# A change to a kernel

A Trainium2 kernel in raw Bass. Each change is traced through the code before it is run; then its result is given, and at the end why.

## The inputs

From the reference program:

~~~python
kernel_name = 'mk_adaln_d1_jaxref_r4_f7cf9a'
~~~

The reference program's inputs, by name, type and shape:

~~~text
L0_attn_x: float32 [4, 1024, 512]
L0_attn_ln1_g: float32 [512]
L0_attn_ln1_b: float32 [512]
L0_attn_ln2_g: float32 [512]
L0_attn_ln2_b: float32 [512]
L0_attn_tm_w: float32 [512]
L0_attn_tm_u: float32 [512]
L0_attn_tm_mu_r: float32 [512]
L0_attn_tm_mu_k: float32 [512]
L0_attn_tm_mu_v: float32 [512]
L0_attn_tm_Wr: float32 [512, 512]
L0_attn_tm_Wk: float32 [512, 512]
L0_attn_tm_Wv: float32 [512, 512]
L0_attn_tm_Wout: float32 [512, 512]
L0_attn_cm_mu_r: float32 [512]
L0_attn_cm_mu_k: float32 [512]
L0_attn_cm_Wr: float32 [512, 512]
L0_attn_cm_Wk: float32 [512, 512]
L0_attn_cm_Wv: float32 [512, 512]
L0_ffn_Wr: float32 [8, 512]
L0_ffn_Wg: float32 [8, 352, 512]
L0_ffn_Wu: float32 [8, 352, 512]
L0_ffn_Wd: float32 [8, 512, 352]
L0_ffn_Wsg: float32 [704, 512]
L0_ffn_Wsu: float32 [704, 512]
L0_ffn_Wsd: float32 [512, 704]
L0_c: float32 [4, 512]
L0_wmod: float32 [512, 3072]
~~~

## The kernel

This version passes the check below. Parts that the changes do not touch are left out, as marked.

~~~python
from contextlib import ExitStack
import concourse.bass as bass
from concourse import mybir
ALU = mybir.AluOpType
ACT = mybir.ActivationFunctionType
AX = mybir.AxisListType
F32 = mybir.dt.float32
F32R = mybir.dt.float32r
I32 = mybir.dt.int32
P = 128
D = 512
C = D // P
B, T = 4, 1024
N = B * T
# ... lines 15 to 20 stand in the diff
        self.sem = sem
# ... lines 22 to 27 stand in the diff
        self.p = offset % 2
        self.n = offset if pair is None else 2 * pair + offset
# ... lines 30 to 37 stand in the diff
    for t in range(-lead, low):
        body(Tile(None, t, count))
    with eng.Fori(0, (high - low) // 2) as k:
        for j in range(2):
            body(Tile(k, low + j, count))
    for t in range(high, count + lag):
        body(Tile(None, t, count))
def build(nc, io, out):
    x_d = io["x"].rearrange("b t d -> (b t) d")
    out_d = out.rearrange("b t d -> (b t) d")
    def scratch(name, shape, dt=F32):
        return nc.dram_tensor(name, shape, dt).ap()
    mod_d = scratch("mod_rows", [B, 6 * D])
    h_d = scratch("h_rows", [N, D])
    o_d = scratch("timemix_rows", [N, D])
# ... lines 53 to 58 stand in the diff
            return at.enter_context(nc.sbuf_tensor(name, shape, dt))
        def sem(name):
            return ctx.enter_context(nc.semaphore(name))
        def pair_of_sems(name):
            return [sem(f"{name}{p}") for p in range(2)]
        def steps(name, *names):
            return Steps(sem(name), *names)
        def flat(ap):
            return ap.rearrange("p a b -> p (a b)")
        psum = [ctx.enter_context(nc.psum_tensor(f"bank{i}", [P, D], F32)) for i in range(8)]
        ident = sb("ident", [P, P])
# ... lines 70 to 74 left out
        G1, B1, G2, B2, MUR, MUK, MUV, MUR2, MUK2 = range(9)
        logits = sb("logits", [P, NT, 8])
        wrt = sb("wrt", [P, C, 8])
# ... lines 78 to 91 stand in the diff
            mod1 = sb("mod1", [P, B, 2, D], at=a1)
            x_t = sb("x_t", [P, 2, D], at=a1)
            st1 = sb("st1", [P, 2, 6], at=a1)
# ... lines 95 to 121 left out
        with ExitStack() as a2:
# ... lines 123 to 143 left out
            x2r_t = sb("x2r_t", [P, 2, D], at=a2)
            xr_t = sb("xr_t", [P, 2, D], at=a2)
# ... lines 146 to 151 stand in the diff
        w_in = pair_of_sems("w_in")
        mod_out = sem("mod_out")
        mod1_in = sem("mod1_in")
        mod2_in = sem("mod2_in")
        x_in = pair_of_sems("x_in")
        h_out = pair_of_sems("h_out")
        o_out = pair_of_sems("o_out")
        h_in = pair_of_sems("h_in")
        o_in = pair_of_sems("o_in")
        x2_out = pair_of_sems("x2_out")
        x2_in = pair_of_sems("x2_in")
# ... lines 163 to 168 stand in the diff
        mod_mm = sem("mod_mm")
        mod_vec = sem("mod_vec")
# ... lines 171 to 173 left out
        ln_vec = steps("ln_vec", "x_stats", "x_moments", "xhat", "scaled", "h", "h_stats", "h_moments", "hhat")
# ... lines 175 to 194 left out
        post2_act = steps("post2_act", "sr2", "relu", "k2")
        tk_pe = steps("tk_pe", "turned", "cv")
        tk_act = steps("tk_act", "k2_hi")
        tk_vec = steps("tk_vec", "k2_lo")
        fin_vec = steps("fin_vec", "y", "gated", "stats", "moments", "xhat", "scaled", "h3")
        fin_pool = steps("fin_pool", "x3", "xres", "var", "rstd")
# ... lines 201 to 206 stand in the diff
            chunks = len(act_hi)
            for i in range(chunks):
                pe.matmul(acc, act_hi[i], w_hi[i], start=(i == 0), stop=False)
                pe.matmul(acc, act_hi[i], w_lo[i], start=False, stop=False)
                last = pe.matmul(acc, act_lo[i], w_hi[i], start=False, stop=(i == chunks - 1))
            return last
        def chunks_of(ap, n=C):
            return [ap[:, c, :] for c in range(n)]
        def turn(pe, bank, rows):
            for c in range(C):
                last = pe.transpose(bank[:, c * P:(c + 1) * P], rows[:, c * P:(c + 1) * P], ident[:])
            return last
        def bank_chunks(bank):
            return bank[:].rearrange("p (c t) -> p c t", c=C)
        PS_R, PS_K, PS_V, PS_O, PS_T1, PS_TR = psum[0:6]
        PS_R2, PS_K2, PS_CV, PS_T2, PS_TK, PS_T3, PS_LG = psum[0:7]
        def wait_a1(eng):
            for p in range(2):
                eng.wait_ge(h_out[p], 16 * (NT // 2))
# ... lines 226 to 241 stand in the diff
            names = ["ln1_g", "ln1_b", "ln2_g", "ln2_b", "mu_r", "mu_k", "mu_v", "mu_r2", "mu_k2"]
            sp.dma_start(cT[:], io["cT"].rearrange("(c p) b -> p c b", p=P)).then_inc(wmod_in, 16)
            for c in range(C):
                sp.dma_start(wmod[:, c, :], io["wmod"].rearrange("(c p) n -> p c n", p=P)[:, c, :]).then_inc(wmod_in, 16)
            for i, name in enumerate(names):
                sp.dma_start(vecs[:, i, :], io[name].rearrange("(c p) -> p c", p=P),
                             allow_slow_non_contiguous=True).then_inc(vec_in, 16)
            sp.dma_start(wrt[:], io["wrT"].rearrange("(c p) e -> p c e", p=P)).then_inc(vec_in, 16)
# ... lines 250 to 262 left out
            def load_x(t):
                row = sp.snap(t.n * P) if t.pair is not None else t.n * P
# ... lines 265 to 267 left out
            def store_h(t):
                row = sp.snap(t.n * P) if t.pair is not None else t.n * P
# ... lines 270 to 284 left out
            def load_ho(t):
                row = sp.snap(t.n * P) if t.pair is not None else t.n * P
# ... lines 287 to 291 left out
            def store_x2(t):
                row = sp.snap(t.n * P) if t.pair is not None else t.n * P
                sp.wait_ge(*x2_pool.done(t.n, "x2"))
                sp.dma_start(x2_d[bass.ds(row, P), :], x2_t[:, t.p, :]).then_inc(x2_out[t.p], 16)
            def load_fin(t):
                row = sp.snap(t.n * P) if t.pair is not None else t.n * P
# ... lines 298 to 303 left out
            def store_xres(t):
                row = sp.snap(t.n * P) if t.pair is not None else t.n * P
                sp.wait_ge(*fin_pool.done(t.n, "xres"))
                sp.dma_start(xres_d[bass.ds(row, P), :], xr_t[:, t.p, :]).then_inc(xres_out[t.p], 16)
            def store_h3(t):
                row = sp.snap(t.n * P) if t.pair is not None else t.n * P
                sp.wait_ge(*fin_vec.done(t.n, "h3"))
                sp.dma_start(h3_d[bass.ds(row, P), :], h3_t[:, t.p, :]).then_inc(h3_out[t.p], 16)
            def a2_step(t):
                for stage_of, shift in ((store_x2, -3), (store_xres, 2), (store_h3, 2), (load_ho, -5), (load_fin, 0)):
                    s = t.back(shift)
# ... lines 315 to 326 stand in the diff
            pool.wait_ge(const_pool, 2)
            pool.affine_select(out=ident[:], in_=ident[:], compare_op=ALU.not_equal, fill=1.0, base=0,
                               pattern=[[-1, P]], channel_multiplier=1).then_inc(const_ready, 1)
            pool.tensor_scalar(keep[:], keep_i[:], 0.0, None, ALU.is_gt).then_inc(const_ready, 1)
            pool.wait_ge(const_ready, CONSTS)
            def x_rstd(t):
                pool.wait_ge(*ln_vec.done(t.n, "x_moments"))
                pool.tensor_tensor(var1[:, 0:1], mv1[:, t.p, 1:2], eps[:], ALU.add).then_inc(ln_pool.sem, 1)
# ... lines 335 to 381 left out
            def rstd_3(t):
                pool.wait_ge(*fin_vec.done(t.n, "moments"))
                pool.tensor_tensor(var2[:, 1:2], mv3[:, t.p, 1:2], eps[:], ALU.add).then_inc(fin_pool.sem, 1)
                pool.wait_ge(*fin_pool.done(t.n, "var"))
                pool.tensor_tensor(rstd3[:, t.p, :], var2[:, 1:2], minus_half[:], ALU.pow).then_inc(fin_pool.sem, 1)
            def a2_step(t):
                for stage_of, shift in ((x3, 2), (rstd_2, -2), (xres, 2), (diff_2, -1), (x2, -3), (rstd_3, 2)):
                    s = t.back(shift)
# ... lines 390 to 397 stand in the diff
                act.wait_ge(w_in[i % 2], 16 * (i // 2) + 16)
                if w == W2[0]:
                    act.wait_ge(mod_mm, 6)
                act.activation(flat(hi[w][:]), stage[i % 2][:], ACT.Copy).then_inc(wsplit_hi, 1)
            act.wait_ge(vec_in, 160)
            act.activation(wrt_hi[:], wrt[:], ACT.Copy).then_inc(wsplit_hi, 1)
            def h1T_of(t):
                act.wait_ge(*t1_pe.done(t.n, "turned"))
                if t.back(1).real():
                    act.wait_ge(*mix_vec.done(t.back(1).n, "first_col"))
                for c in range(C):
                    last = act.activation(h1T[:, t.p, c, 1:P + 1], PS_T1[:, c * P:(c + 1) * P], ACT.Identity,
# ... lines 410 to 473 left out
            def h3hi(t):
                if t.back(1).real():
                    act.wait_ge(*t3_pe.done(t.back(1).n, "logits"))
                act.wait_ge(*t3_pe.done(t.n, "turned"))
                act.activation(flat(h3_hi[:]), PS_T3[:], ACT.Copy).then_inc(t3_act.sem, 1)
            def a2_step(t):
                for stage_of, shift in ((k2hi, 1), (sr2_of, 0), (h2T_of, -1), (mix2_hi, -1), (k2_of, 0), (h3hi, 3)):
                    s = t.back(shift)
# ... lines 482 to 487 stand in the diff
            MOD_ORDER = [SA, CA, SB, CB, GA, GB]
            step = 0
            for i, m in enumerate(MOD_ORDER):
                dve.wait_ge(mod_mm, 6)
                if m in (GA, GB):
                    dve.wait_ge(mod_vec, step)
                    dve.tensor_scalar(gate_sign, psum[m][0:B, :], 0.0, 2.0, ALU.is_ge, ALU.mult).then_inc(mod_vec, 1)
                    dve.tensor_scalar(gate_neg, psum[m][0:B, :], -1.0, 0.25, ALU.mult, ALU.max).then_inc(mod_vec, 1)
# ... lines 496 to 663 left out
            def h3_of(t):
                batch = t.n // TPB
# ... lines 666 to 683 left out
            def logits_out(t):
                dve.wait_ge(*t3_pe.done(t.n, "logits"))
                dve.tensor_scalar(logits[:, bass.ds(t.n, 1), :].rearrange("p a e -> p (a e)"), PS_LG[:, 0:8], 1.0, None,
                                  ALU.mult).then_inc(t3_vec.sem, 1)
            def a2_step(t):
                for stage_of, shift in ((y_of, 2), (stats_2, -2), (k2lo, 1), (gated, 2), (moments_2, -2),
                                        (first_col_2, -1), (mixes_2, -1), (stats_3, 2), (mix_lo_2, -1), (moments_3, 2),
                                        (xhat_2, -2), (h3_of, 2), (h3lo, 3), (logits_out, 3)):
                    s = t.back(shift)
# ... lines 693 to 698 stand in the diff
            for m in range(6):
                for c in range(C):
                    last = pe.matmul(psum[m][0:B, :], cT[:, c, :], wmod[:, c, m * D:(m + 1) * D], start=(c == 0),
                                     stop=(c == C - 1))
                last.then_inc(mod_mm, 1)
# ... lines 704 to 777 left out
            def router(t):
                if t.back(1).real():
                    pe.wait_ge(*t3_vec.done(t.back(1).n, "copied"))
                pe.wait_ge(*t3_vec.done(t.n, "h3_lo"))
                product(pe, PS_LG[:, 0:8], chunks_of(h3_hi), chunks_of(h3_lo), chunks_of(wrt_hi),
                        chunks_of(wrt_lo)).then_inc(t3_pe.sem, 1)
            def a2_step(t):
                for stage_of, shift in ((r2, 0), (tk, 1), (t2, -1), (t3, 3), (k2, 0), (cv, 1), (router, 3)):
                    s = t.back(shift)
# ... lines 787 to 792 stand in the diff
    from concourse.bass_utils import run_bass_kernel_spmd as run
    def a(name):
        return np.asarray(inputs["L0_" + name])
    arrays = {"x": a("attn_x"), "cT": a("c").T, "wmod": a("wmod"), "u": a("attn_tm_u"), "wrT": a("ffn_Wr").T}
    for mine, name in (("ln1_g", "ln1_g"), ("ln1_b", "ln1_b"), ("ln2_g", "ln2_g"), ("ln2_b", "ln2_b"),
                       ("mu_r", "tm_mu_r"), ("mu_k", "tm_mu_k"), ("mu_v", "tm_mu_v"), ("mu_r2", "cm_mu_r"),
                       ("mu_k2", "cm_mu_k")):
        arrays[mine] = a("attn_" + name)
# ... lines 801 to 806 stand in the diff
          for name, v in arrays.items()}
    out = nc.dram_tensor("out", (B, T, D), F32, kind="ExternalOutput").ap()
    build(nc, io, out)
    r = run(nc, [{"in_" + name: v for name, v in arrays.items()}], core_ids=[0])
    return r.results[0]["out"]
~~~

## The check

Each version is built for the chip and then run in the instruction-level simulator with its race detector on. The run must end, and the outputs must be finite and agree with the reference within bounds. A version can fail by a data race, a semaphore race, a deadlock, NaN or inf, wrong values, a read of memory that it has not written, or a refusal by the build. The simulator fills memory that was never written with NaN and refuses most reads of bytes that still belong to an earlier tile.

## Change 1, to the kernel above

~~~diff
--- before.py
+++ after.py
@@ -15,6 +15,13 @@
 NT = N // P
 TPB = T // P
 EPS = 1e-5
+E = 8
+F = 352
+FK = -(-F // P)
+GU = 2 * F
+RAW = C * GU + FK * D
+R = 2 * P
+NJ = (2 * N + E * (R - 1)) // R
 LN_1E8 = 18.420680743952367
 class Steps:
     def __init__(self, sem, *names):
@@ -22,6 +29,11 @@
         self.at = {name: i + 1 for i, name in enumerate(names)}
     def done(self, n, name):
         return self.sem, n * len(self.at) + self.at[name]
+class Apart:
+    def __init__(self, sem, prefix, *names):
+        self.sem_of = {name: sem(f"{prefix}_{name}") for name in names}
+    def done(self, n, name):
+        return self.sem_of[name], n + 1
 class Tile:
     def __init__(self, pair, offset, count):
         self.pair, self.offset, self.count = pair, offset, count
@@ -30,8 +42,15 @@
         self.half = offset // 2 if pair is None else pair + offset // 2
     def back(self, d):
         return Tile(self.pair, self.offset - d, self.count)
+    def unit(self, half):
+        return Unit(2 * self.n + half, half)
     def real(self):
         return self.pair is not None or 0 <= self.offset < self.count
+class Unit:
+    def __init__(self, n, half):
+        self.n, self.half = n, half
+    def back(self, d):
+        return Unit(self.n - d, (self.half - d) % 2)
 def sweep(eng, count, lead, lag, body):
     low = lag + 2 + lag % 2
     high = count - lead - (count - lead) % 2
@@ -53,6 +72,9 @@
     x2_d = scratch("x2_rows", [N, D])
     xres_d = scratch("xres_rows", [N, D])
     h3_d = scratch("h3_rows", [N, D])
+    base_d = scratch("base_rows", [N, D])
+    xs_d = scratch("expert_in_rows", [NJ * R, D])
+    ys_d = scratch("expert_out_rows", [NJ * R, D])
     ctx = ExitStack()
     with ctx:
         def sb(name, shape, dt=F32, at=ctx):
@@ -78,14 +100,16 @@
         wrt_hi = sb("wrt_hi", [P, C, 8], F32R)
         wrt_lo = sb("wrt_lo", [P, C, 8], F32R)
         bridge_col = sb("bridge_col", [P, 1])
+        zero_rows = sb("zero_rows", [P, D])
         W1 = ["r", "k", "v", "o"]
         W2 = ["r2", "k2", "v2"]
         hi, lo = {}, {}
+        mixing = ctx.enter_context(ExitStack())
         for w in W1:
-            hi[w], lo[w] = sb(f"w_{w}_hi", [P, C, D], F32R), sb(f"w_{w}_lo", [P, C, D], F32R)
+            hi[w], lo[w] = sb(f"w_{w}_hi", [P, C, D], F32R, mixing), sb(f"w_{w}_lo", [P, C, D], F32R, mixing)
         with ExitStack() as first:
             wmod = sb("wmod", [P, C, 6 * D], at=first)
-        region2 = ctx.enter_context(ExitStack())
+        region2 = mixing.enter_context(ExitStack())
         for w in W2:
             hi[w], lo[w] = sb(f"w_{w}_hi", [P, C, D], F32R, region2), sb(f"w_{w}_lo", [P, C, D], F32R, region2)
         with ExitStack() as a1:
@@ -146,6 +170,56 @@
             h3_t = sb("h3_t", [P, 2, D], at=a2)
             h3_hi = sb("h3_hi", [P, C, P], F32R, a2)
             h3_lo = sb("h3_lo", [P, C, P], F32R, a2)
+        mixing.close()
+        gu_hi, gu_lo, dn_hi, dn_lo = [], [], [], []
+        def expert_weights(i, at):
+            gu_hi.append(sb(f"gu{i}_hi", [P, C, GU], F32R, at))
+            gu_lo.append(sb(f"gu{i}_lo", [P, C, GU], F32R, at))
+            dn_hi.append(sb(f"dn{i}_hi", [P, FK, D], F32R, at))
+            dn_lo.append(sb(f"dn{i}_lo", [P, FK, D], F32R, at))
+        raw = [sb(f"raw{i}", [P, RAW]) for i in range(2)]
+        ex_x = sb("ex_x", [P, 2, D])
+        ex_x_hi = sb("ex_x_hi", [P, 2, C, P], F32R)
+        ex_x_lo = sb("ex_x_lo", [P, 2, C, P], F32R)
+        sg_t = sb("sg_t", [P, F])
+        hid = sb("hid", [P, 2, FK * P])
+        hid_hi = sb("hid_hi", [P, FK, P], F32R)
+        hid_lo = sb("hid_lo", [P, FK, P], F32R)
+        y_rows = sb("y_rows", [P, 2, D])
+        sc_t = [y_rows[:, i, :] for i in range(2)]
+        w1 = sb("w1", [P, NT, 1])
+        w2 = sb("w2", [P, NT, 1])
+        slots = sb("slots", [P, 2, NT], I32)
+        eid = sb("eid", [P, NJ], I32)
+        expert_weights(2, ctx)
+        with ExitStack() as before_experts:
+            at = before_experts
+            mod3 = sb("mod3", [P, B, D], at=at)
+            base_t = sb("base_t", [P, 2, D], at=at)
+            xres_t = sb("xres_t", [P, 2, D], at=at)
+            route = {name: sb("route_" + name, [P, NT, E], at=at) for name in
+                     ("ex", "sc", "oh1", "oh2", "tmp", "both", "cur", "nxt", "pos")}
+            row = {name: sb("route_" + name, [P, NT, 1], at=at) for name in ("mx", "sum", "rec", "pick", "s1", "s2")}
+            iota_e = sb("iota_e", [P, NT, E], at=at)
+            iota_ei = sb("iota_ei", [P, NT, E], I32, at)
+            count = {name: sb("route_" + name, [P, 1, E], at=at) for name in ("total", "padded", "end", "end2", "start")}
+            count_i = sb("count_i", [P, E], I32, at)
+            first_row = sb("first_row", [P, NJ, E], at=at)
+            first_row_i = sb("first_row_i", [P, NJ, E], I32, at)
+            below = sb("below", [P, NJ, E], at=at)
+            eid_f = sb("eid_f", [P, NJ, 1], at=at)
+            earlier = sb("earlier", [P, P], at=at)
+            ones = sb("ones", [P, P], at=at)
+        expert_weights(3, ctx)
+        with ExitStack() as at:
+            cb_gb = sb("cb_gb", [P, B, D], at=at)
+            cb_base = sb("cb_base", [P, 2, D], at=at)
+            cb_y1 = sb("cb_y1", [P, 2, D], at=at)
+            cb_y2 = sb("cb_y2", [P, 2, D], at=at)
+            cb_out = sb("cb_out", [P, 2, D], at=at)
+        for i in range(2):
+            expert_weights(i, ctx)
+        gu_hi, gu_lo, dn_hi, dn_lo = (w[2:] + w[:2] for w in (gu_hi, gu_lo, dn_hi, dn_lo))
         vec_in = sem("vec_in")
         wmod_in = sem("wmod_in")
         u_in = sem("u_in")
@@ -163,6 +237,21 @@
         xr_in = pair_of_sems("xr_in")
         xres_out = pair_of_sems("xres_out")
         h3_out = pair_of_sems("h3_out")
+        zero_out = sem("zero_out")
+        raw_in = pair_of_sems("raw_in")
+        mod3_in = sem("mod3_in")
+        sx_in = pair_of_sems("sx_in")
+        sr_in = pair_of_sems("sr_in")
+        base_out = pair_of_sems("base_out")
+        sc_in = pair_of_sems("sc_in")
+        sc_out = pair_of_sems("sc_out")
+        ex_in = pair_of_sems("ex_in")
+        ys_out = pair_of_sems("ys_out")
+        gb_in = sem("gb_in")
+        cb_in = pair_of_sems("cb_in")
+        y1_in = pair_of_sems("y1_in")
+        y2_in = pair_of_sems("y2_in")
+        final_out = pair_of_sems("final_out")
         const_pool = sem("const_pool")
         const_ready = sem("const_ready")
         silu_c = sem("silu_c")
@@ -201,6 +290,32 @@
         t3_pe = steps("t3_pe", "turned", "logits")
         t3_act = steps("t3_act", "h3_hi")
         t3_vec = steps("t3_vec", "h3_lo", "copied")
+        zeroed = sem("zeroed")
+        ex_const_i = sem("ex_const_i")
+        ex_const = sem("ex_const")
+        pad_ready = sem("pad_ready")
+        route_vec = sem("route_vec")
+        route_exp = sem("route_exp")
+        route_pe = sem("route_pe")
+        route_done = sem("route_done")
+        sh_split_hi = sem("sh_split_hi")
+        sh_split_lo = sem("sh_split_lo")
+        shx_pe = steps("shx_pe", "turned")
+        shx_act = steps("shx_act", "hi")
+        shx_vec = steps("shx_vec", "lo")
+        shu_pe = Apart(sem, "shu_pe", "up", "turned", "down")
+        shu_act = steps("shu_act", "silu", "hid_hi")
+        shu_vec = Apart(sem, "shu_vec", "hid", "hid_lo")
+        base_vec = steps("base_vec", "gated", "base")
+        rx_pe = steps("rx_pe", "turned")
+        rx_act = steps("rx_act", "hi")
+        rx_vec = steps("rx_vec", "lo")
+        ru_pe = Apart(sem, "ru_pe", "up", "turned", "down")
+        ru_act = steps("ru_act", "silu", "hid_hi")
+        ru_vec = Apart(sem, "ru_vec", "hid", "hid_lo", "y")
+        rw_hi_act = steps("rw_hi_act", "gu_hi", "dn_hi")
+        rw_lo_vec = steps("rw_lo_vec", "gu_lo", "dn_lo")
+        cb_vec = steps("cb_vec", "first", "both", "gated", "out")
         ORDER = W1 + W2
         NW = len(ORDER)
         def product(pe, acc, act_hi, act_lo, w_hi, w_lo):
@@ -226,16 +341,37 @@
                 eng.wait_ge(o_out[p], 16 * (NT // 2))
         MOD_DONE = 14
         CONSTS = 5
+        ROUTE_BOTH = 17
         def bridge(dve, reached):
             dve.wait_ge(*reached)
             dve.tensor_copy(bridge_col[:], eps[:])
-        def finish_sync(sp):
-            sp.wait_ge(*fin_vec.done(NT - 1, "h3"))
+        def flat_of(weights, t):
+            return flat(weights[2 + t.p][:])
+        def scatter(pool, n):
+            pool.wait_ge(sc_in[n % 2], 16 * (n // 2) + 16)
+            for k in range(2):
+                pool.indirect_dma_start(xs_d, bass.IndirectOffsetOnAxis(ap=slots[:, k, n:n + 1], axis=0),
+                                        sc_t[n % 2], None).then_inc(sc_out[n % 2], 16)
+        def load_raw(sp, i, gu_rows, dn_rows):
+            whole = FK - 1
+            sp.dma_start(raw[i][:, 0:C * GU], gu_rows).then_inc(raw_in[i], 16)
+            sp.dma_start(raw[i][:, C * GU:C * GU + whole * D].rearrange("p (k d) -> p k d", k=whole),
+                         dn_rows[0:whole * P, :].rearrange("(k p) d -> p k d", p=P)).then_inc(raw_in[i], 16)
+            sp.dma_start(raw[i][0:F - whole * P, C * GU + whole * D:RAW], dn_rows[whole * P:F, :]).then_inc(raw_in[i], 16)
+        def wait_a2(eng):
+            eng.wait_ge(*t3_vec.done(NT - 1, "copied"))
             for p in range(2):
-                sp.wait_ge(xres_out[p], 16 * (NT // 2))
-                sp.wait_ge(h3_out[p], 16 * (NT // 2))
-            sp.dma_start(out_d, xres_d).then_inc(vec_in, 16)
-            sp.wait_ge(vec_in, 176)
+                eng.wait_ge(xres_out[p], 16 * (NT // 2))
+                eng.wait_ge(h3_out[p], 16 * (NT // 2))
+        def wait_shared(eng):
+            for p in range(2):
+                eng.wait_ge(base_out[p], 16 * (NT // 2))
+        def wait_routed(eng):
+            for p in range(2):
+                eng.wait_ge(ys_out[p], 16 * NJ)
+        PS_X, PS_G, PS_U, PS_H, PS_RT, PS_Y = psum[0], psum[1:3], psum[3:5], psum[5], psum[6], psum[7]
+        PS_PRE = PS_RT[:, 0:NT * E].rearrange("p (t e) -> p t e", e=E)
+        PS_TOT = PS_RT[:, NT * E:2 * NT * E].rearrange("p (t e) -> p t e", e=E)
         block = ctx.enter_context(nc.Block())
         @block.sync
         def _(sp):
@@ -315,12 +451,84 @@
                     if s.real():
                         stage_of(s)
             sweep(sp, NT, 5, 2, a2_step)
-            finish_sync(sp)
+            wait_a2(sp)
+            for i in range(2):
+                sp.wait_ge(pad_ready, 2)
+                load_raw(sp, i, io["sh_gu"][i], io["sh_dn"][i])
+            for b in range(B):
+                sp.dma_start(mod3[:, b, :], mod_d[b, 5 * D:6 * D].partition_broadcast(P)).then_inc(mod3_in, 16)
+            def load_shared(t):
+                row_of = sp.snap(t.n * P) if t.pair is not None else t.n * P
+                if t.back(2).real():
+                    sp.wait_ge(*shx_pe.done(t.back(2).n, "turned"))
+                sp.dma_start(ex_x[:, t.p, :], h3_d[bass.ds(row_of, P), :]).then_inc(sx_in[t.p], 16)
+                if t.back(2).real():
+                    sp.wait_ge(*base_vec.done(t.back(2).n, "base"))
+                sp.dma_start(xres_t[:, t.p, :], xres_d[bass.ds(row_of, P), :]).then_inc(sr_in[t.p], 16)
+            def store_base(t):
+                row_of = sp.snap(t.n * P) if t.pair is not None else t.n * P
+                sp.wait_ge(*base_vec.done(t.n, "base"))
+                sp.dma_start(base_d[bass.ds(row_of, P), :], base_t[:, t.p, :]).then_inc(base_out[t.p], 16)
+            def shared_step(t):
+                for stage_of, shift in ((store_base, 2), (load_shared, -2)):
+                    st = t.back(shift)
+                    if st.real():
+                        stage_of(st)
+            sweep(sp, NT, 2, 2, shared_step)
+            sp.wait_ge(route_done, 1)
+            def load_expert(t):
+                e = sp.value_load(eid[0:1, bass.ds(t.n, 1)], min_val=0, max_val=E - 1)
+                if t.back(2).real():
+                    sp.wait_ge(*rw_lo_vec.done(t.back(2).n, "dn_lo"))
+                else:
+                    sp.wait_ge(sh_split_lo, 4)
+                load_raw(sp, t.p, io["ex_gu"][bass.ds(e, 1)].rearrange("a p c -> (a p) c"),
+                         io["ex_dn"][bass.ds(e, 1)].rearrange("a f d -> (a f) d"))
+            def load_rows(t):
+                for half in range(2):
+                    u = t.unit(half)
+                    row_of = sp.snap(u.n * P) if t.pair is not None else u.n * P
+                    if t.back(1).real():
+                        sp.wait_ge(*rx_pe.done(u.back(2).n, "turned"))
+                    sp.dma_start(ex_x[:, half, :], xs_d[bass.ds(row_of, P), :]).then_inc(ex_in[half], 16)
+            for t in (Tile(None, j, NJ) for j in range(2)):
+                load_expert(t)
+            for p in range(2):
+                sp.wait_ge(sc_out[p], 32 * (NT // 2))
+            wait_shared(sp)
+            def routed_step(t):
+                if t.back(-1).real():
+                    load_rows(t.back(-1))
+                if t.real() and t.back(-2).real():
+                    load_expert(t.back(-2))
+            sweep(sp, NJ, 2, 0, routed_step)
+            wait_routed(sp)
+            for b in range(B):
+                sp.dma_start(cb_gb[:, b, :], mod_d[b, 5 * D:6 * D].partition_broadcast(P)).then_inc(gb_in, 16)
+            def load_base(t):
+                row_of = sp.snap(t.n * P) if t.pair is not None else t.n * P
+                if t.back(2).real():
+                    sp.wait_ge(*cb_vec.done(t.back(2).n, "out"))
+                sp.dma_start(cb_base[:, t.p, :], base_d[bass.ds(row_of, P), :]).then_inc(cb_in[t.p], 16)
+            def store_out(t):
+                row_of = sp.snap(t.n * P) if t.pair is not None else t.n * P
+                sp.wait_ge(*cb_vec.done(t.n, "out"))
+                sp.dma_start(out_d[bass.ds(row_of, P), :], cb_out[:, t.p, :]).then_inc(final_out[t.p], 16)
+            def combine_step(t):
+                for stage_of, shift in ((store_out, 1), (load_base, -2)):
+                    st = t.back(shift)
+                    if st.real():
+                        stage_of(st)
+            sweep(sp, NT, 2, 1, combine_step)
+            for p in range(2):
+                sp.wait_ge(final_out[p], 16 * (NT // 2))
+            sp.wait_ge(zero_out, 16)
         @block.gpsimd
         def _(pool):
             pool.memset(ident[:], 0.0).then_inc(const_pool, 1)
             pool.iota(keep_i[:].rearrange("p (t c) -> p t c", c=C), [[0, NT // TPB], [1, TPB], [0, C]], base=0,
                       channel_multiplier=0).then_inc(const_pool, 1)
+            pool.memset(zero_rows[:], 0.0).then_inc(zeroed, 1)
             pool.memset(eps[:], EPS).then_inc(const_ready, 1)
             pool.memset(minus_half[:], -0.5).then_inc(const_ready, 1)
             pool.memset(h1T[:, 1, :, P:P + 1], 0.0).then_inc(const_ready, 1)
@@ -390,8 +598,37 @@
                     if s.real():
                         stage_of(s)
             sweep(pool, NT, 3, 2, a2_step)
+            wait_a2(pool)
+            pool.iota(iota_ei[:], [[0, NT], [1, E]], base=-E, channel_multiplier=0).then_inc(ex_const_i, 1)
+            pool.iota(first_row_i[:], [[R, NJ], [0, E]], base=0, channel_multiplier=0).then_inc(ex_const_i, 1)
+            pool.memset(ones[:], 1.0).then_inc(ex_const_i, 1)
+            pool.wait_ge(ex_const_i, 3)
+            pool.tensor_copy(iota_e[:], iota_ei[:]).then_inc(ex_const, 1)
+            pool.tensor_copy(first_row[:], first_row_i[:]).then_inc(ex_const, 1)
+            pool.affine_select(out=earlier[:], in_=ones[:], compare_op=ALU.is_gt, fill=0.0, base=0,
+                               pattern=[[1, P]], channel_multiplier=-1).then_inc(ex_const, 1)
+            pool.wait_ge(route_done, 1)
+            pool.wait_ge(zero_out, 16)
+            for n in range(NT):
+                if n >= 2:
+                    pool.wait_ge(sc_out[n % 2], 32 * (n // 2))
+                pool.dma_start(sc_t[n % 2], h3_d[n * P:(n + 1) * P, :]).then_inc(sc_in[n % 2], 16)
+                if n >= 1:
+                    scatter(pool, n - 1)
+            scatter(pool, NT - 1)
+            wait_routed(pool)
+            for n in range(NT):
+                if n >= 2:
+                    pool.wait_ge(*cb_vec.done(n - 2, "both"))
+                for k, (rows, arrived) in enumerate(((cb_y1, y1_in), (cb_y2, y2_in))):
+                    pool.indirect_dma_start(rows[:, n % 2, :], None, ys_d,
+                                            bass.IndirectOffsetOnAxis(ap=slots[:, k, n:n + 1], axis=0)
+                                            ).then_inc(arrived[n % 2], 16)
         @block.scalar
         def _(act):
+            act.wait_ge(zeroed, 1)
+            act.dma_start(xs_d.rearrange("(p r) d -> p r d", p=P),
+                          zero_rows[:].unsqueeze(1).to_broadcast([P, NJ * R // P, D])).then_inc(zero_out, 16)
             act.wait_ge(wmod_in, 16 * (C + 1))
             act.activation(cT[:], cT[:], ACT.Silu).then_inc(silu_c, 1)
             for i, w in enumerate(ORDER):
@@ -482,6 +719,77 @@
                     if s.real():
                         stage_of(s)
             sweep(act, NT, 1, 3, a2_step)
+            wait_a2(act)
+            act.wait_ge(route_vec, 2)
+            act.activation(route["ex"][:], route["ex"][:], ACT.Exp).then_inc(route_exp, 1)
+            for i in range(2):
+                act.wait_ge(raw_in[i], 48)
+                act.activation(flat(gu_hi[i][:]), raw[i][:, 0:C * GU], ACT.Copy).then_inc(sh_split_hi, 1)
+                act.activation(flat(dn_hi[i][:]), raw[i][:, C * GU:RAW], ACT.Copy).then_inc(sh_split_hi, 1)
+            def hidhi(u, first, pe_steps, act_steps):
+                if not first:
+                    act.wait_ge(*pe_steps.done(u.back(1).n, "down"))
+                act.wait_ge(*pe_steps.done(u.n, "turned"))
+                act.activation(flat(hid_hi[:]), PS_H[:, 0:FK * P], ACT.Copy).then_inc(act_steps.sem, 1)
+            def silu(u, first, pe_steps, act_steps, vec_steps):
+                if not first:
+                    act.wait_ge(*vec_steps.done(u.back(1).n, "hid"))
+                act.wait_ge(*pe_steps.done(u.n, "up"))
+                act.activation(sg_t[:], PS_G[u.half][:, 0:F], ACT.Silu).then_inc(act_steps.sem, 1)
+            def shared_x_hi(t):
+                if t.back(2).real():
+                    act.wait_ge(*shu_pe.done(t.back(2).unit(1).n, "up"))
+                act.wait_ge(*shx_pe.done(t.n, "turned"))
+                act.activation(flat(ex_x_hi[:, t.p]), PS_X[:], ACT.Copy).then_inc(shx_act.sem, 1)
+            def shared_step(t):
+                if t.back(-1).real():
+                    shared_x_hi(t.back(-1))
+                for half in range(2):
+                    before = t if half else t.back(1)
+                    if before.real():
+                        u = before.unit(1 - half)
+                        hidhi(u, not before.back(1).real() and half, shu_pe, shu_act)
+                    if t.real():
+                        silu(t.unit(half), not t.back(1).real() and not half, shu_pe, shu_act, shu_vec)
+            sweep(act, NT, 1, 1, shared_step)
+            wait_shared(act)
+            act.wait_ge(sc_out[0], 32 * (NT // 2))
+            act.wait_ge(sc_out[1], 32 * (NT // 2))
+            def expert_hi(t, part):
+                if part == 0:
+                    if t.back(2).real():
+                        act.wait_ge(*ru_pe.done(t.back(2).unit(1).n, "down"))
+                    act.wait_ge(raw_in[t.p], 48 * t.half + 96)
+                    act.activation(flat_of(gu_hi, t), raw[t.p][:, 0:C * GU], ACT.Copy).then_inc(rw_hi_act.sem, 1)
+                else:
+                    act.activation(flat_of(dn_hi, t), raw[t.p][:, C * GU:RAW], ACT.Copy).then_inc(rw_hi_act.sem, 1)
+            def routed_x_hi(u, first):
+                if not first:
+                    act.wait_ge(*ru_pe.done(u.back(2).n, "up"))
+                act.wait_ge(*rx_pe.done(u.n, "turned"))
+                act.activation(flat(ex_x_hi[:, u.half]), PS_X[:], ACT.Copy).then_inc(rx_act.sem, 1)
+            def store_y(t, half):
+                u = t.unit(half)
+                row_of = act.snap(u.n * P) if t.pair is not None else u.n * P
+                act.wait_ge(*ru_vec.done(u.n, "y"))
+                act.dma_start(ys_d[bass.ds(row_of, P), :], y_rows[:, half, :]).then_inc(ys_out[half], 16)
+            def routed_step(t):
+                for half in range(2):
+                    before = t if half else t.back(1)
+                    after = t.back(-1) if half else t
+                    if t.back(-1).real():
+                        expert_hi(t.back(-1), half)
+                    if half and t.back(-1).real():
+                        routed_x_hi(t.back(-1).unit(0), not t.real())
+                    if not half and t.real():
+                        routed_x_hi(t.unit(1), not t.back(1).real())
+                    if before.real():
+                        hidhi(before.unit(1 - half), not before.back(1).real() and half, ru_pe, ru_act)
+                    if t.real():
+                        silu(t.unit(half), not t.back(1).real() and not half, ru_pe, ru_act, ru_vec)
+                    if t.back(1).real():
+                        store_y(t.back(1), half)
+            sweep(act, NJ, 1, 1, routed_step)
         @block.vector
         def _(dve):
             SA, CA, GA, SB, CB, GB = range(6)
@@ -693,6 +1001,161 @@
                     if s.real():
                         stage_of(s)
             sweep(dve, NT, 2, 3, a2_step)
+            wait_a2(dve)
+            for i in range(2):
+                dve.memset(raw[i][F % P:P, RAW - D:RAW], 0.0).then_inc(pad_ready, 1)
+            dve.memset(hid[:, :, F:FK * P], 0.0).then_inc(pad_ready, 1)
+            taken = [0]
+            def link(instruction):
+                taken[0] += 1
+                instruction.then_inc(route_vec, 1)
+                dve.wait_ge(route_vec, taken[0])
+            def over_e(ap):
+                return ap.to_broadcast([P, NT, E])
+            link(dve.tensor_reduce(row["mx"][:, :, 0], logits[:], AX.X, ALU.max))
+            link(dve.tensor_tensor(route["ex"][:], logits[:], over_e(row["mx"][:]), ALU.subtract))
+            dve.wait_ge(route_exp, 1)
+            link(dve.tensor_reduce(row["sum"][:, :, 0], route["ex"][:], AX.X, ALU.add))
+            link(dve.reciprocal(row["rec"][:], row["sum"][:]))
+            link(dve.tensor_tensor(route["sc"][:], route["ex"][:], over_e(row["rec"][:]), ALU.mult))
+            dve.wait_ge(ex_const, 3)
+            for w, hot in ((w1, "oh1"), (w2, "oh2")):
+                link(dve.tensor_reduce(w[:, :, 0], route["sc"][:], AX.X, ALU.max))
+                link(dve.tensor_tensor(route["tmp"][:], route["sc"][:], over_e(w[:]), ALU.is_equal))
+                link(dve.tensor_tensor(route["tmp"][:], route["tmp"][:], iota_e[:], ALU.mult))
+                link(dve.tensor_reduce(row["pick"][:, :, 0], route["tmp"][:], AX.X, ALU.min))
+                link(dve.tensor_tensor(route[hot][:], iota_e[:], over_e(row["pick"][:]), ALU.is_equal))
+                if hot == "oh1":
+                    link(dve.scalar_tensor_tensor(flat(route["sc"][:]), flat(route["oh1"][:]), -2.0, flat(route["sc"][:]),
+                                                  ALU.mult, ALU.add))
+            link(dve.tensor_tensor(route["both"][:], route["oh1"][:], route["oh2"][:], ALU.add))
+            assert taken[0] == ROUTE_BOTH
+            dve.wait_ge(route_pe, 1)
+            link(dve.tensor_copy(route["cur"][:], PS_TOT))
+            cur, nxt = "cur", "nxt"
+            s = 1
+            while s < NT:
+                link(dve.tensor_copy(route[nxt][:, 0:s, :], route[cur][:, 0:s, :]))
+                link(dve.tensor_tensor(route[nxt][:, s:NT, :], route[cur][:, s:NT, :], route[cur][:, 0:NT - s, :], ALU.add))
+                cur, nxt = nxt, cur
+                s *= 2
+            link(dve.tensor_copy(count["total"][:], route[cur][:, NT - 1:NT, :]))
+            link(dve.tensor_tensor(route["pos"][:], route[cur][:], PS_TOT, ALU.subtract))
+            link(dve.tensor_tensor(route["pos"][:], route["pos"][:], PS_PRE, ALU.add))
+            link(dve.tensor_scalar(count_i[:], flat(count["total"][:]), float(R - 1), None, ALU.add))
+            link(dve.tensor_scalar(count_i[:], count_i[:], -R, None, ALU.bitwise_and))
+            link(dve.tensor_copy(flat(count["padded"][:]), count_i[:]))
+            link(dve.tensor_copy(count["end"][:], count["padded"][:]))
+            cur, nxt = "end", "end2"
+            s = 1
+            while s < E:
+                link(dve.tensor_copy(count[nxt][:, :, 0:s], count[cur][:, :, 0:s]))
+                link(dve.tensor_tensor(count[nxt][:, :, s:E], count[cur][:, :, s:E], count[cur][:, :, 0:E - s], ALU.add))
+                cur, nxt = nxt, cur
+                s *= 2
+            link(dve.tensor_tensor(count["start"][:], count[cur][:], count["padded"][:], ALU.subtract))
+            link(dve.tensor_tensor(route["pos"][:], route["pos"][:], count["start"][:].to_broadcast([P, NT, E]), ALU.add))
+            for k, hot in enumerate(("oh1", "oh2")):
+                link(dve.tensor_tensor(route["tmp"][:], route[hot][:], route["pos"][:], ALU.mult))
+                link(dve.tensor_reduce(row["s1"][:, :, 0], route["tmp"][:], AX.X, ALU.add))
+                link(dve.tensor_copy(slots[:, k, :], row["s1"][:, :, 0]))
+            link(dve.tensor_tensor(below[:], count[cur][:].to_broadcast([P, NJ, E]), first_row[:], ALU.is_le))
+            link(dve.tensor_reduce(eid_f[:, :, 0], below[:], AX.X, ALU.add))
+            link(dve.tensor_scalar(eid_f[:], eid_f[:], float(E - 1), None, ALU.min))
+            dve.tensor_copy(eid[:], eid_f[:, :, 0]).then_inc(route_done, 1)
+            for i in range(2):
+                dve.wait_ge(sh_split_hi, 2 * i + 2)
+                dve.tensor_tensor(flat(gu_lo[i][:]), raw[i][:, 0:C * GU], flat(gu_hi[i][:]).bitcast(F32),
+                                  ALU.subtract).then_inc(sh_split_lo, 1)
+                dve.tensor_tensor(flat(dn_lo[i][:]), raw[i][:, C * GU:RAW], flat(dn_hi[i][:]).bitcast(F32),
+                                  ALU.subtract).then_inc(sh_split_lo, 1)
+            dve.wait_ge(mod3_in, 16 * B)
+            dve.wait_ge(pad_ready, 3)
+            def hid_of(u, pe_steps, act_steps, vec_steps, first):
+                if not first:
+                    dve.wait_ge(*pe_steps.done(u.back(2).n, "turned"))
+                dve.wait_ge(*act_steps.done(u.n, "silu"))
+                dve.tensor_tensor(hid[:, u.half, 0:F], PS_U[u.half][:, 0:F], sg_t[:], ALU.mult).then_inc(vec_steps.sem_of["hid"], 1)
+            def hidlo(u, act_steps, vec_steps):
+                dve.wait_ge(*act_steps.done(u.n, "hid_hi"))
+                dve.tensor_tensor(flat(hid_lo[:]), PS_H[:, 0:FK * P], flat(hid_hi[:]).bitcast(F32),
+                                  ALU.subtract).then_inc(vec_steps.sem_of["hid_lo"], 1)
+            def x_lo(slot, number, act_steps, vec_steps):
+                dve.wait_ge(*act_steps.done(number, "hi"))
+                dve.tensor_tensor(flat(ex_x_lo[:, slot]), PS_X[:], flat(ex_x_hi[:, slot]).bitcast(F32),
+                                  ALU.subtract).then_inc(vec_steps.sem, 1)
+            def base_of(t):
+                batch = t.n // TPB
+                if t.back(2).real():
+                    dve.wait_ge(base_out[t.p], 16 * t.half)
+                dve.wait_ge(*shu_pe.done(t.unit(1).n, "down"))
+                dve.tensor_tensor(base_t[:, t.p, :], PS_Y[:], mod3[:, bass.ds(batch, 1), :].rearrange("p a d -> p (a d)"),
+                                  ALU.mult).then_inc(base_vec.sem, 1)
+                dve.wait_ge(sr_in[t.p], 16 * t.half + 16)
+                dve.wait_ge(*base_vec.done(t.n, "gated"))
+                dve.tensor_tensor(base_t[:, t.p, :], base_t[:, t.p, :], xres_t[:, t.p, :], ALU.add).then_inc(base_vec.sem, 1)
+            def shared_step(t):
+                if t.back(-1).real():
+                    x_lo(t.back(-1).p, t.back(-1).n, shx_act, shx_vec)
+                for half in range(2):
+                    before = t if half else t.back(1)
+                    if before.real():
+                        hidlo(before.unit(1 - half), shu_act, shu_vec)
+                    if t.real():
+                        hid_of(t.unit(half), shu_pe, shu_act, shu_vec, not t.back(1).real())
+                if t.back(1).real():
+                    base_of(t.back(1))
+            sweep(dve, NT, 1, 1, shared_step)
+            wait_shared(dve)
+            for p in range(2):
+                dve.wait_ge(sc_out[p], 32 * (NT // 2))
+            def expert_lo(t, part):
+                w_hi, w_lo = (gu_hi, gu_lo) if part == 0 else (dn_hi, dn_lo)
+                cols = slice(0, C * GU) if part == 0 else slice(C * GU, RAW)
+                dve.wait_ge(*rw_hi_act.done(t.n, "gu_hi" if part == 0 else "dn_hi"))
+                dve.tensor_tensor(flat_of(w_lo, t), raw[t.p][:, cols], flat_of(w_hi, t).bitcast(F32),
+                                  ALU.subtract).then_inc(rw_lo_vec.sem, 1)
+            def y_of_unit(u, t):
+                if t.back(1).real():
+                    dve.wait_ge(ys_out[u.half], 16 * t.n)
+                dve.wait_ge(*ru_pe.done(u.n, "down"))
+                dve.tensor_copy(y_rows[:, u.half, :], PS_Y[:]).then_inc(ru_vec.sem_of["y"], 1)
+            def routed_step(t):
+                for half in range(2):
+                    before = t if half else t.back(1)
+                    if half and t.back(-1).real():
+                        x_lo(0, t.back(-1).unit(0).n, rx_act, rx_vec)
+                    if not half and t.real():
+                        x_lo(1, t.unit(1).n, rx_act, rx_vec)
+                    if before.real():
+                        hidlo(before.unit(1 - half), ru_act, ru_vec)
+                    if t.real():
+                        hid_of(t.unit(half), ru_pe, ru_act, ru_vec, not t.back(1).real())
+                    if t.back(-1).real():
+                        expert_lo(t.back(-1), half)
+                    if before.real():
+                        y_of_unit(before.unit(1 - half), before)
+            sweep(dve, NJ, 1, 1, routed_step)
+            wait_routed(dve)
+            dve.wait_ge(gb_in, 16 * B)
+            def combine(t):
+                batch = t.n // TPB
+                dve.wait_ge(y1_in[t.p], 16 * t.half + 16)
+                if t.back(2).real():
+                    dve.wait_ge(final_out[t.p], 16 * t.half)
+                dve.tensor_scalar(cb_out[:, t.p, :], cb_y1[:, t.p, :], w1[:, bass.ds(t.n, 1), :].rearrange("p a b -> p (a b)"),
+                                  None, ALU.mult).then_inc(cb_vec.sem, 1)
+                dve.wait_ge(y2_in[t.p], 16 * t.half + 16)
+                dve.wait_ge(*cb_vec.done(t.n, "first"))
+                dve.scalar_tensor_tensor(cb_out[:, t.p, :], cb_y2[:, t.p, :], w2[:, bass.ds(t.n, 1), :].rearrange("p a b -> p (a b)"),
+                                         cb_out[:, t.p, :], ALU.mult, ALU.add).then_inc(cb_vec.sem, 1)
+                dve.wait_ge(*cb_vec.done(t.n, "both"))
+                dve.tensor_tensor(cb_out[:, t.p, :], cb_out[:, t.p, :], cb_gb[:, bass.ds(batch, 1), :].rearrange("p a d -> p (a d)"),
+                                  ALU.mult).then_inc(cb_vec.sem, 1)
+                dve.wait_ge(cb_in[t.p], 16 * t.half + 16)
+                dve.wait_ge(*cb_vec.done(t.n, "gated"))
+                dve.tensor_tensor(cb_out[:, t.p, :], cb_out[:, t.p, :], cb_base[:, t.p, :], ALU.add).then_inc(cb_vec.sem, 1)
+            sweep(dve, NT, 0, 0, combine)
         @block.tensor
         def _(pe):
             pe.wait_ge(silu_c, 1)
@@ -787,6 +1250,85 @@
                     if s.real():
                         stage_of(s)
             sweep(pe, NT, 1, 3, a2_step)
+            wait_a2(pe)
+            def route_counts():
+                pe.wait_ge(route_vec, ROUTE_BOTH)
+                hot = flat(route["both"][:])
+                pe.matmul(PS_RT[:, 0:NT * E], earlier[:], hot, start=True, stop=True)
+                pe.matmul(PS_RT[:, NT * E:2 * NT * E], ones[:], hot, start=True, stop=True).then_inc(route_pe, 1)
+            def up(u, x_slot, w, first, second, pe_steps, act_steps, vec_steps):
+                if not first and not second:
+                    pe.wait_ge(*vec_steps.done(u.back(2).n, "hid"))
+                for bank, col in ((PS_G[u.half], 0), (PS_U[u.half], F)):
+                    last = product(pe, bank[:, 0:F], chunks_of(ex_x_hi[:, x_slot]), chunks_of(ex_x_lo[:, x_slot]),
+                                   [gu_hi[w][:, c, col:col + F] for c in range(C)],
+                                   [gu_lo[w][:, c, col:col + F] for c in range(C)])
+                last.then_inc(pe_steps.sem_of["up"], 1)
+            def turn_hid(u, first, pe_steps, vec_steps):
+                if not first:
+                    pe.wait_ge(*vec_steps.done(u.back(1).n, "hid_lo"))
+                pe.wait_ge(*vec_steps.done(u.n, "hid"))
+                for c in range(FK):
+                    last = pe.transpose(PS_H[:, c * P:(c + 1) * P], hid[:, u.half, c * P:(c + 1) * P], ident[:])
+                last.then_inc(pe_steps.sem_of["turned"], 1)
+            def down(u, w, start, stop, pe_steps, vec_steps):
+                pe.wait_ge(*vec_steps.done(u.n, "hid_lo"))
+                for c in range(FK):
+                    pe.matmul(PS_Y[:], hid_hi[:, c, :], dn_hi[w][:, c, :], start=start and c == 0, stop=False)
+                    pe.matmul(PS_Y[:], hid_hi[:, c, :], dn_lo[w][:, c, :], start=False, stop=False)
+                    last = pe.matmul(PS_Y[:], hid_lo[:, c, :], dn_hi[w][:, c, :], start=False, stop=stop and c == FK - 1)
+                last.then_inc(pe_steps.sem_of["down"], 1)
+            def turn_shared(t):
+                if t.back(1).real():
+                    pe.wait_ge(*shx_vec.done(t.back(1).n, "lo"))
+                pe.wait_ge(sx_in[t.p], 16 * t.half + 16)
+                turn(pe, PS_X, ex_x[:, t.p, :]).then_inc(shx_pe.sem, 1)
+            def shared_step(t):
+                if t.back(-1).real():
+                    turn_shared(t.back(-1))
+                for half in range(2):
+                    before = t if half else t.back(1)
+                    u = before.unit(1 - half)
+                    if before.real():
+                        turn_hid(u, not before.back(1).real() and half, shu_pe, shu_vec)
+                    if t.real():
+                        if half == 0:
+                            pe.wait_ge(*shx_vec.done(t.n, "lo"))
+                        up(t.unit(half), t.p, half, not t.back(1).real(), False, shu_pe, shu_act, shu_vec)
+                    if before.real():
+                        if half and before.back(1).real():
+                            pe.wait_ge(*base_vec.done(before.back(1).n, "gated"))
+                        down(u, 1 - half, half == 1, half == 0, shu_pe, shu_vec)
+            route_counts()
+            pe.wait_ge(sh_split_lo, 4)
+            sweep(pe, NT, 1, 1, shared_step)
+            wait_shared(pe)
+            def turn_rows(t, half, first):
+                u = t.unit(half)
+                if not first:
+                    pe.wait_ge(*rx_vec.done(u.back(1).n, "lo"))
+                pe.wait_ge(ex_in[half], 16 * t.n + 16)
+                turn(pe, PS_X, ex_x[:, half, :]).then_inc(rx_pe.sem, 1)
+            def routed_step(t):
+                for half in range(2):
+                    before = t if half else t.back(1)
+                    if half and t.back(-1).real():
+                        turn_rows(t.back(-1), 0, not t.real())
+                    if not half and t.real():
+                        turn_rows(t, 1, False)
+                    u = before.unit(1 - half)
+                    if before.real():
+                        turn_hid(u, not before.back(1).real() and half, ru_pe, ru_vec)
+                    if t.real():
+                        pe.wait_ge(*rx_vec.done(t.unit(half).n, "lo"))
+                        if half == 0:
+                            pe.wait_ge(*rw_lo_vec.done(t.n, "dn_lo"))
+                        up(t.unit(half), half, 2 + t.p, not t.back(1).real(), False, ru_pe, ru_act, ru_vec)
+                    if before.real():
+                        if half == 0 or before.back(1).real():
+                            pe.wait_ge(*ru_vec.done(u.back(1).n, "y"))
+                        down(u, 2 + before.p, True, True, ru_pe, ru_vec)
+            sweep(pe, NJ, 1, 1, routed_step)
 def kernel(**inputs):
     import numpy as np
     import concourse.bacc as bacc
@@ -801,6 +1343,13 @@
     for mine, name in (("w_r", "tm_Wr"), ("w_k", "tm_Wk"), ("w_v", "tm_Wv"), ("w_o", "tm_Wout"), ("w_r2", "cm_Wr"),
                        ("w_k2", "cm_Wk"), ("w_v2", "cm_Wv")):
         arrays[mine] = a("attn_" + name).T
+    def gate_up(gate, up):
+        both = np.concatenate([gate.transpose(0, 2, 1), up.transpose(0, 2, 1)], axis=2)
+        return both.reshape(-1, C, P, GU).transpose(0, 2, 1, 3).reshape(-1, P, C * GU)
+    arrays["sh_gu"] = gate_up(a("ffn_Wsg").reshape(2, F, D), a("ffn_Wsu").reshape(2, F, D))
+    arrays["sh_dn"] = a("ffn_Wsd").T.reshape(2, F, D)
+    arrays["ex_gu"] = gate_up(a("ffn_Wg"), a("ffn_Wu"))
+    arrays["ex_dn"] = a("ffn_Wd").transpose(0, 2, 1)
     arrays = {name: np.ascontiguousarray(v) for name, v in arrays.items()}
     nc = bacc.Bacc("TRN2", target_bir_lowering=False, num_devices=1)
     io = {name: nc.dram_tensor("in_" + name, v.shape, mybir.dt.from_np(v.dtype), kind="ExternalInput").ap()
~~~

### Trace

1. The hunks, in order.
 - Constants: `E = 8`, `F = 352`, `FK = 3`, `GU = 704`, `RAW = 4352`, `R = 256`, `NJ = (8192 + 2040) // 256 = 39`.
 - Classes: `Apart` (one semaphore per step) and `Unit` (in the routed phase, a 128-row half of a 256-row tile).
 - DRAM scratch: `base_d`, `xs_d`, `ys_d`.
 - SBUF: `zero_rows`, a closable `mixing` stack, and then `raw`, `ex_x*`, `hid*`, `y_rows` (aliased as `sc_t`), routing tiles, four weight sets and the combine tiles.
 - About 60 new semaphores, and PSUM names over banks 0 to 7.
 - `finish_sync` is replaced by `wait_a2`, `wait_shared` and `wait_routed`.
 - New code on all five engines: routing, shared expert, scatter, routed experts, combine.
 - Host: rearranged expert arrays.

2. Space. After `mixing.close()` the common tiles take 59420 B. One weight set is 11264·2 + 6144·2 = 34816 B. Set 2 ends at 94236. The `before_experts` tiles take 33532 B, under set 3, which ends at 129052. Sets 0 and 1 end at 198684. `zero_rows`, `logits`, `ident` and the `wrt` tiles add about 4 KiB. The remaining persistent tiles are in lines left out, so the total cannot be formed; nothing printed exceeds the roughly 208 KiB that the Trainium skill's SBUF page gives.

3. Weight indices. Sets are appended in the order 2, 3, 0, 1, and `w[2:] + w[:2]` gives 0, 1, 2, 3. Set 3 overlays the routing tiles, `mod3` and `base_t`. Its first writer is ACT, after `wait_shared(act)`. `base_out` at 256 follows all `base_of` on DVE, which follow routing. Closed.

4. Is `ROUTE_BOTH = 17` right? Five links reach `sc`. The first pick takes six (6 to 11), the second five (12 to 16), and `both` is 17. The assert holds. PE waits 17, and DVE then waits `route_pe`. ACT needs only `route_vec` 2 for `Exp`. No cycle here.

5. Counts in PSUM. `PS_RT` columns 0:256 and 256:512 fill bank 6. Each is one start-and-stop matmul, so the second start clears bits only, which the Trainium skill's PSUM page says leaves the data. `earlier[p, j] = 1` for j > p, so `PS_PRE` is an exclusive prefix. `iota_e` is e − 8, and the min picks the lowest tied expert. Padded counts sum to at most 39·256 rows, so `NJ` suffices.

6. Is any row of `xs_d` unwritten? ACT zeroes 128·78 = 9984 rows, and Pool waits `zero_out` 16 before scattering. `sc_out[p]` grows by 32 per tile over 16 tiles to 512, which is what SP, ACT and DVE wait for. `y_rows` is written by DVE only after that. Closed. Two scatters can be in flight together, but their slots are distinct rows.

7. Padding. `raw[i][96:128, RAW-D:RAW]` and `hid[:, :, 352:384]` are zeroed. Loads touch only partitions 0:96 of that last chunk, so the pad survives every expert load. SP waits `pad_ready` 2 before the raw loads, and those two increments are the first two on DVE.

8. Shared phase, step t. PE runs `turn(t+1)`, `turn_hid(t-1,u1)`, `up(t,0)`, `down(t-1,u1)`, `turn_hid(t,u0)`, `up(t,1)`, `down(t,u0)`. ACT runs `shared_x_hi(t+1)`, `hidhi(t-1,u1)`, `silu(t,0)`, `hidhi(t,u0)`, `silu(t,1)`. `shared_x_hi(t+1)` waits for `up` of tile t-1, unit 1, which PE issued in step t-1. `hidhi(t-1,u1)` waits for `down(t-1,u0)`, also from PE step t-1. `down(t,u0)` waits `gated` of t-1, and DVE reaches that after `hid_of(t,u1)`, fed by `up(t,1)`, which PE has already issued. On SP, `load_shared(t+2)` issues the `ex_x` DMA before it waits for `base` of t, so the next turn is fed. This phase drains.

9. Routed phase, tile numbers. `sweep(..., 39, 1, 1)` has low 4 and high 38: t = -1 to 3 unrolled, 17 pairs for 4 to 37, then 38 and 39. SP uses lead 2, lag 0, giving -2 to 1, pairs for 2 to 35, then 36 to 38, with experts 0 and 1 preloaded. `raw_in[p]` targets are 96, 144, and so on; the shared load gave 48. Counts agree.

10. ACT in the routed phase, first trips.
 - t = -1: `expert_hi(0)` has no wait on PE, since tile -2 is not real. Parts 0 and 1 go out, with `routed_x_hi` of unit 0 between part 1 and the step's end.
 - t = 0, half 0: `expert_hi(1, 0)` (no PE wait), `routed_x_hi` of unit 1, `silu` of unit 0. Half 1: `expert_hi(1, 1)`, `routed_x_hi` of unit 2, `hidhi` of unit 0, `silu` of unit 1. `ru_act` now stands at 3: silu 0, hid_hi 0, silu 1.
 - t = 1, half 0: the first call is `expert_hi(t.back(-1), half)`, tile 2. `t.back(2)` is tile 0, which is real, so ACT executes `act.wait_ge(*ru_pe.done(t.back(2).unit(1).n, "down"))`. Unit 1 gives `Apart.done` = 2, so ACT waits for `ru_pe_down` ≥ 2.

11. Can PE supply that second `down` while ACT is blocked? `down` of unit 0 runs in PE step 0, half 1, and brings `ru_pe_down` to 1. `down` of unit 1 is in PE step 1, half 0 (`before = t.back(1)`, `u = before.unit(1)`). It begins with `pe.wait_ge(*vec_steps.done(u.n, "hid_lo"))`, that is `ru_vec_hid_lo` ≥ 2.

12. Can DVE supply `hid_lo` of unit 1? `hidlo` begins with `dve.wait_ge(*act_steps.done(u.n, "hid_hi"))`. `ru_act` has two steps per unit, so unit 1 needs 1·2 + 2 = 4. The fourth increment is `hidhi(before.unit(1 - half), ...)` in ACT step 1, half 0. In `routed_step` that line stands after `expert_hi(t.back(-1), half)` and `routed_x_hi`.

13. Is there a way round? ACT waits `ru_pe_down` ≥ 2, PE waits `ru_vec_hid_lo` ≥ 2, DVE waits `ru_act` ≥ 4, and `ru_act` is 3 with its next increment behind ACT's own wait. Waits on one engine's stream are met in program order, and this is raw code with no scheduler to move the call. No other engine increments any of the three. The cycle closes on every schedule and for every routing of tokens. The shared loop escapes it because its front wait names `up`, not `down`.

14. Remaining places. The combine phase reads `cb_y1` and `cb_y2` under `y1_in` and `y2_in`, and the reuse wait on `both` covers both tiles. `cb_*` overlays set 0, last read in the shared phase and ordered by `wait_routed`. These lines are never reached. `wait_routed` on SP, Pool and DVE wants 16·39 = 624, and the stores stop before that.

15. Weighing. The bitwise mask immediate and the overlapping scatters are only possible concerns. The ACT–PE–DVE cycle at routed step 1 is certain, with no earlier printed fault. The forecast is that the run stops at ACT's wait for `ru_pe_down` ≥ 2 and never ends.

Verdict before the run: it deadlocks (chance of passing: 3 in 100).

### Result

The version deadlocked.

~~~text
DeadlockException: Deadlock detected!
simulate(): machine quiescent with 25 timeline(s) still parked — deadlock:
  core 0 I-1804: parked on SemWait { wait: SyncWait { sync_type: semaphore, id: 144, ant_name: Some("ys_out0"), wait_mode: sem_ge_imm, wait_value: Some(624), wait_reg: None }, receive_overhead_ns: 8 }
  core 0 I-2771: parked on SemWait { wait: SyncWait { sync_type: semaphore, id: 218, ant_name: Some("ru_pe_down"), wait_mode: sem_ge_imm, wait_value: Some(2), wait_reg: None }, receive_overhead_ns: 4 }
  core 0 I-4579: parked on SemWait { wait: SyncWait { sync_type: semaphore, id: 214, ant_name: Some("rx_act"), wait_mode: sem_ge_imm, wait_value: Some(4), wait_reg: None }, receive_overhead_ns: 7 }
  core 0 I-7201: parked on SemWait { wait: SyncWait { sync_type: semaphore, id: 221, ant_name: Some("ru_vec_hid_lo"), wait_mode: sem_ge_imm, wait_value: Some(2), wait_reg: None }, receive_overhead_ns: 29 }
[cut]
~~~

## Trying a fix

Steps 10 to 13 found this fault: ACT holds at `ru_pe_down` 2 and PE at `ru_vec_hid_lo` 2. DVE parks one call earlier than step 12 names, at `rx_act` 4 in `x_lo`. The repair must let `gu_hi` wait for `up`, and `dn_hi` for `down`.

~~~diff
--- before.py
+++ after.py
@@ -759,8 +759,10 @@
                 if part == 0:
                     if t.back(2).real():
-                        act.wait_ge(*ru_pe.done(t.back(2).unit(1).n, "down"))
+                        act.wait_ge(*ru_pe.done(t.back(2).unit(1).n, "up"))
                     act.wait_ge(raw_in[t.p], 48 * t.half + 96)
                     act.activation(flat_of(gu_hi, t), raw[t.p][:, 0:C * GU], ACT.Copy).then_inc(rw_hi_act.sem, 1)
                 else:
+                    if t.back(2).real():
+                        act.wait_ge(*ru_pe.done(t.back(2).unit(1).n, "down"))
                     act.activation(flat_of(dn_hi, t), raw[t.p][:, C * GU:RAW], ACT.Copy).then_inc(rw_hi_act.sem, 1)
             def routed_x_hi(u, first):
~~~

Part 0 overwrites only weights that `up` of tile t-1 has finished reading, and PE issues that `up` one step earlier. Part 1 runs after `hidhi` of unit 1, so its wait for `down` can be met. `gu_lo` and `dn_lo` stay ordered through `rw_hi_act`. The patch adds no space and no increment. The remaining risk lies in the routed tail and the combine phase, which the deadlock kept from running; their printed counts agree. Chance of passing: 78 in 100.

The patched version passed the check.

The run confirms that the routed loop now drains, and that the routed tail and the combine phase, which the deadlock had kept from running, pass the check; the patched version was not run on a chip. The patch cures the fault and adds no order: the `gu_hi` copy waits for less than before, and the `dn_hi` copy keeps its wait for `down`. It gives up no part of the change. The "must" of the try is too strong: by the printed code, moving the `expert_hi` call behind `hidhi` in the step would also let the wait for `down` be met, though that was not run. The two edits of the patch were not tested apart.

## Why change 1 failed

The deciding rule is that each engine meets the waits in its stream in program order, so a wait cannot be met by work that depends on a later instruction of the same stream. The wait that closes the cycle, and the reload of expert weights in a loop that it guards, are both new with the change. A chip would hang too; the Trainium skill's page on hangs names an unsatisfiable set of semaphore waits as a cause.

The trace in hindsight. The forecast of a deadlock was right, and steps 10 to 13 decided it. Step 13 is false in "DVE waits `ru_act` ≥ 4": DVE first meets `x_lo(1, t.unit(1).n, ...)` for unit 3, so it stops at `rx_act`, as the try says. The `ru_act` wait of step 12 is real but lies behind that one. The increments that both need stand behind the same ACT wait, so the cycle holds. The message bears out step 8, since ACT, PE and DVE had got past the shared phase. The pass of the patched version settles in the simulator the mask and scatter doubts of step 15. Step 2 left the space total open on lines left out; the build accepted it.

To carry over. When a software-pipelined loop in raw code puts a buffer-reuse wait at the head of an engine's step, check that the awaited instruction needs nothing the same engine issues after that wait, in that step or a later one. Where one wait guards two buffers with different last readers, check each against its own last reader.
